# A change to a kernel

A Trainium2 kernel in raw Bass. Each change is traced through the code before it is run; then its result is given, and at the end why.

## The inputs

The reference program's inputs, by name, type and shape:

~~~text
x: float32 [3125, 256]
src: int32 [53125]
dst: int32 [53125]
edge_attr_64: float32 [53125, 64]
edge_weight: float32 [53125]
edge_weight1: float32 [53125, 1]
L0_gnn_Wq: float32 [256, 256]
L0_gnn_Wk: float32 [256, 256]
L0_gnn_Wv: float32 [256, 256]
L0_gnn_W1: float32 [64, 256]
L0_gnn_b1: float32 [256]
L0_gnn_W2: float32 [256, 8]
L0_gnn_b2: float32 [8]
L0_gnn_Wo: float32 [256, 256]
L0_gnn_bo: float32 [256]
L1_gnn_W: float32 [256, 256]
L1_gnn_b: float32 [256]
L2_gnn_W: float32 [256, 512]
L2_gnn_b: float32 [256]
L3_gnn_W: float32 [256, 256]
L3_gnn_b: float32 [256]
~~~

## The kernel

This version passes the check below. Parts that the changes do not touch are left out, as marked.

~~~python
import concourse.bass as bass
from concourse import mybir
from contextlib import ExitStack
F32 = mybir.dt.float32
I32 = mybir.dt.int32
BF16 = mybir.dt.bfloat16
F16 = mybir.dt.float16
ALU = mybir.AluOpType
ACT = mybir.ActivationFunctionType
AX = mybir.AxisListType
P = 128
N = 3125
D = 256
FC = D // P
E = 53125
HEADS = 8
HD = D // HEADS
FE = 64
TG = 8
EG = TG * P
NG = -(-E // EG)
NG += NG % 2
EP = NG * EG
NT = NG * TG
PJ = EP // P
NB = -(-N // P)
NP = NB * P
NA = NP + P
LAG = 3
LOOPED = NG // 2 - LAG
BIG = 1.0e30
XW = HEADS + 2
EPS = 1e-5
SW = 32
ST = 7
STRIPS = 2 * NG
PER_BLOCK = P // SW
SC = NB * SW
SET_BLOCKS = 5
SETS = NB // SET_BLOCKS
SPLIT_BANK = 512 // SW
PASS_SCORE, PASS_VALUE, PASS_GCN1, PASS_GCN2, PASS_SAGE, PASS_SG1, PASS_SG2, PASS_SG3 = range(8)
HOPS = [PASS_VALUE, PASS_GCN1, PASS_GCN2, PASS_SAGE, PASS_SG1, PASS_SG2, PASS_SG3]
TABLED = [PASS_VALUE, PASS_GCN1, PASS_GCN2, PASS_SG3]
SUMMED = [PASS_VALUE, PASS_GCN1, PASS_GCN2, PASS_SAGE]
BUILDS = [PASS_GCN2, PASS_SAGE]
COUNTED = [PASS_SG1, PASS_SG2, PASS_SG3]
DENSE = {PASS_VALUE: 0, PASS_GCN2: 1, PASS_SAGE: 3, PASS_SG3: 4}
TURNED = [PASS_VALUE, PASS_GCN2, PASS_SG3]
def gnn_program(nc, a, out):
    ctx = ExitStack()
    with ctx:
        def sb(name, shape, dt=F32):
            return ctx.enter_context(nc.sbuf_tensor(name, shape, dt))
        def sem(name):
            return ctx.enter_context(nc.semaphore(name))
        def dram(name, shape):
            return nc.dram_tensor(name, shape, F32).ap()
# ... lines 59 to 62 left out
        counts = nc.dram_tensor("counts", [STRIPS // PER_BLOCK, P, NB, P], BF16).ap()
# ... lines 64 to 168 left out
        def parts_of(hi_mid, lo):
            v = [hi_mid[:, 0:NB * D], hi_mid[:, NB * D:2 * NB * D], lo]
            return [t.rearrange("p (b f) -> p b f", b=NB) for t in v]
        parts = [parts_of(accb, gathb[:, 0:NB * D]), parts_of(hfb, gathb[:, NB * D:2 * NB * D])]
        banks = ctx.enter_context(nc.psum_tensor("banks", [P, 8, 512], F32))
        B_ROWS, B_TURN = 6, 7
        Q_BANKS = [4, 5, 0, 1]
        def part(first, width):
            return gathf[:, first:first + width]
# ... lines 178 to 302 left out
        N_LOADS = 23
        STAGES = ["scores", "tails_f", "chain_f", "tails_b", "chain_b", "shifted"]
        PHASE = {name: v + 1 for v, name in enumerate(STAGES)}
        block = ctx.enter_context(nc.Block())
        def hop_no(q):
            return HOPS.index(q)
        def blocks_before(q, only=HOPS):
            return NB * sum(1 for p in only if p < q)
        def choose_path(eng, windows_path, any_order_path):
            eng.wait_ge(path_known, 1)
            fits = eng.value_load(path_i[0:1, 0:1], min_val=0, max_val=1)
            with eng.If(fits == 1):
                windows_path()
            with eng.Else():
                any_order_path()
        def gathered(eng, k, half, i, n):
            eng.wait_ge(gath_done[k][half], i * (8 * TG) + 8 * TG * (NG // 2 * n + 1))
        def each_group(eng, body):
            with eng.Fori(0, NG // 2) as i:
                for k in range(2):
                    body(i * 2 + k, k, i)
        def each_block_pair(eng, body):
            with eng.Fori(0, NB // 2) as i:
                for k in range(2):
                    body(i * 2 + k, k, i)
            for b in range(NB // 2 * 2, NB):
                body(b, b % 2, b // 2)
        def store_block(eng, q, b, n):
            done = blocks_before(q, TABLED)
            eng.wait_ge(tab_ready, b + (done + 2))
            dst = out if q == PASS_SG3 else table[q + 1]
            eng.dma_start(dst[bass.ds(b * P, n), :], tab_row[0:n, :]).then_inc(tab_stored, 16)
            eng.wait_ge(tab_stored, b * 16 + (16 * done + 16))
            eng.sem_inc(tab_free, 1)
        def odd_block_pairs(eng, t0, body):
            with eng.Fori(0, NB // 2) as i:
                for k in range(2):
                    body(i * 2 + k, (t0 + k) % 2, i)
            for b in range(NB // 2 * 2, NB):
                body(b, (t0 + b) % 2, b // 2)
# ... lines 343 to 347 left out
            def w_view(t):
                return t.rearrange("(c p) f -> p c f", p=P)
            def load_xt(b, k):
                sp.wait_ge(qkv_done, b + 1)
                sp.dma_start(xst[:, k, :, :], a["x_t"].rearrange("(c p) n -> p c n", p=P)[:, :, bass.ds(b * P, P)]
                             ).then_inc(xt_in[k], 16)
# ... lines 354 to 374 left out
            def store_qkv(b, k):
                sp.wait_ge(qkv_act, b + 3)
                for n, to in enumerate((q_table, k_table, v_table)):
                    sp.dma_start(to[bass.ds(b * P, P), :], qkv_out[:, k, n * D:(n + 1) * D]).then_inc(qkv_stored[k], 16)
            def free_qkv(k, i):
                sp.wait_ge(qkv_stored[k], i * 48 + 48)
                sp.sem_inc(qkv_free, 1)
# ... lines 382 to 430 left out
                def score_io(g, k, i):
                    first = sp.value_load(base_i[0:1, bass.ds(g, 1)], min_val=0, max_val=NA - P)
                    sp.wait_ge(qk_done, g * 4 + 4)
                    sp.dma_start(dst_row[:, k, :], a["dst_rows"][bass.ds(g, 1), :].partition_broadcast(P)).then_inc(dst_in[k], 16)
                    sp.dma_start(q_win[:, k, :], q_table[bass.ds(first, P), :]).then_inc(qwin_done[k], 16)
                    sp.wait_ge(hid_done, g * 4 + 4)
                    sp.dma_start(ef[:, k, :], a["ef_t"][:, bass.ds(g * EG, EG)]).then_inc(ef_done[k], 16)
# ... lines 438 to 449 left out
                def store_table(q, b):
                    store_block(sp, q, b, P)
# ... lines 452 to 458 left out
                def store_counts(q, m):
                    n = BUILDS.index(q) * (NG // 4)
                    sp.wait_ge(strip_out, m * PER_BLOCK + (PER_BLOCK * (n + 1) + 1))
                    sp.dma_start(counts[bass.ds(m + n, 1), :, :, :].rearrange("a p c n -> p (a c) n"), c_build).then_inc(c_stored, 16)
                    sp.wait_ge(c_stored, m * 16 + (16 * n + 16))
                    sp.sem_inc(c_free, 1)
# ... lines 465 to 479 left out
                def load_nth(t, k, b):
                    if not isinstance(t, int) or t >= 2:
                        sp.wait_ge(hop_done, t - 1)
                    sp.dma_start(c_slot[:, k, :, :], counts[bass.ds(b, 1), :, :, :].rearrange("a p c n -> p (a c) n")
                                 ).then_inc(c_in[k], 16)
# ... lines 485 to 591 left out
            def copy_qkv(b, k, i):
                act.wait_ge(qkv_done, b + 3)
                act.wait_ge(qkv_free, b + 1)
                nc.scalar.activation(qkv_out[:, k, :].rearrange("p (n f) -> p n f", n=3), banks[:, 3 * k:3 * k + 3, 0:D], ACT.Copy
                                     ).then_inc(qkv_act, 1)
# ... lines 597 to 621 left out
                def score_copies(g, k, i):
                    for u in range(4):
                        half, c = u // 2, u % 2
                        act.wait_ge(hid_done, g * 4 + (u + 9))
                        act.wait_ge(s_done, g * 2 + (half + 1))
                        nc.scalar.activation(hid[:, u, :], banks[:, 2 + u % 2, :], ACT.Relu, bias=b1c[:, c:c + 1]
                                             ).then_inc(hid_evac, 1)
                each_group(act, score_copies)
                act.wait_ge(phase, PHASE["shifted"])
                nc.scalar.activation(s_run, s_run, ACT.Exp).then_inc(exps_done, 1)
                def root(dst, src, done, biased=False):
                    if biased:
                        nc.scalar.activation(dst, src, ACT.Sqrt, bias=eps[:, :]).then_inc(done, 1)
                    else:
                        nc.scalar.activation(dst, src, ACT.Sqrt).then_inc(done, 1)
                def scale(j, b):
                    return node[:, j, bass.ds(b, 1)]
                def x_block(b):
                    return x_rows[:, bass.ds(b, 1), :].rearrange("p a d -> p (a d)")
                def stage_block(q, b):
                    done = blocks_before(q)
                    groups = min(2 * (b + LAG), NG) if isinstance(b, int) else b * 2 + 2 * LAG
                    act.wait_ge(evac_done, groups + (NG * hop_no(q) + 2))
                    act.wait_ge(pe_a, b + (done + 1))
                    if q == PASS_VALUE:
                        nc.scalar.activation(den_stage[:, :], den[:, bass.ds(b * P, P)], ACT.Copy)
                    if q == PASS_SAGE:
                        nc.scalar.activation(x_stage[:, :].unsqueeze(1), x_rows[:, bass.ds(b, 1), :], ACT.Copy)
                    nc.scalar.activation(stage[:, :, :], acc[:, :, bass.ds(b * P, P)], ACT.Copy).then_inc(staged, 1)
                    if q == PASS_VALUE:
                        act.wait_ge(deg_done, b + 1)
                        root(dstd[:, :], blk_sc[:, 16:17], dstd_done)
                def turn_block(q, b):
                    if q in DENSE:
                        bank_sem = pe_a if q == PASS_SAGE else pe_b
                        before = blocks_before(q) + 1 if q == PASS_SAGE else blocks_before(q, TURNED)
                        act.wait_ge(bank_sem, b + (before + 1))
                        nc.scalar.activation(turned[:, :, :], banks[:, B_TURN, 0:D].rearrange("p (c n) -> p c n", c=FC), ACT.Copy
                                             ).then_inc(turn_done, 1)
                def finish_block(q, b):
                    if q in DENSE:
                        act.wait_ge(var_done, b + (blocks_before(q, DENSE) + 1))
                        root(std[:, :], mv[:, 1:2], std_done, biased=True)
                    if q == PASS_SAGE:
                        act.wait_ge(x_done, b + (blocks_before(q, SUMMED) + 1))
                        nc.scalar.activation(h_rows[:, bass.ds(b, 1), :].rearrange("p a d -> p (a d)"), x_block(b), ACT.Copy,
                                             scale=scale(NORM, b)).then_inc(u_ready, 1)
                        return
                    act.wait_ge(tab_free, b + (blocks_before(q, TABLED) + 1))
                    act.wait_ge(x_done, b + (blocks_before(q, SUMMED) + 1))
                    if q == PASS_VALUE:
                        nc.scalar.activation(tab_row[:, :], x_block(b), ACT.Copy, scale=scale(DINV, b)).then_inc(tab_ready, 1)
                    elif q == PASS_GCN1:
                        nc.scalar.activation(tab_row[:, :], rows[:, :], ACT.Copy, scale=scale(DINV, b)).then_inc(tab_ready, 1)
                    else:
                        nc.scalar.activation(tab_row[:, :], x_block(b), ACT.Copy).then_inc(tab_ready, 1)
                def strip_copy(q, i, k):
                    n = BUILDS.index(q) * NG
                    act.wait_ge(strip_done, i * 2 + (n + k + 2))
                    act.wait_ge(c_free, i // 2 + (BUILDS.index(q) * (NG // 4) + 1))
                    at = i % 2 * (2 * SW) + k * SW
                    nc.scalar.activation(c_build[:, 0:SPLIT_BANK, bass.ds(at, SW)],
                                         banks[:, 2, :].rearrange("p (c n) -> p c n", n=SW), ACT.Copy)
                    nc.scalar.activation(c_build[:, SPLIT_BANK:NB, bass.ds(at, SW)],
                                         banks[:, 5, 0:SC - 512].rearrange("p (c n) -> p c n", n=SW), ACT.Copy).then_inc(strip_out, 1)
                for q in SUMMED:
                    if q in BUILDS:
                        with act.Fori(0, LAG) as i:
                            for k in range(2):
                                strip_copy(q, i, k)
                    with act.Fori(LAG, NG // 2) as i:
                        stage_block(q, i - LAG)
                        if q in BUILDS:
                            strip_copy(q, i, 0)
                        turn_block(q, i - LAG)
                        if q in BUILDS:
                            strip_copy(q, i, 1)
                        finish_block(q, i - LAG)
                    for b in range(LOOPED, NB):
                        stage_block(q, b)
                        turn_block(q, b)
                        finish_block(q, b)
                    if q == PASS_GCN1:
                        act.wait_ge(norm_ready, 1)
                        root(node[:, NORM2, :], node[:, OUTDEG, :], norm_root)
                def split(stage_no, b, src, to, factor=None):
                    hi, mid, _ = parts[to]
                    n = stage_no * NB
                    kw = {} if factor is None else {"scale": factor}
                    if factor is not None:
                        act.wait_ge(lo_done, b + n)
                        nc.scalar.activation(tab_row[:, :], src, ACT.Copy, **kw)
                    nc.scalar.activation(hi[:, bass.ds(b, 1), :].rearrange("p a d -> p (a d)"), src, ACT.Copy, **kw).then_inc(hi_done, 1)
                def middle(stage_no, b, to, rest):
                    act.wait_ge(rest1, b + (stage_no * NB + 1))
                    nc.scalar.activation(parts[to][1][:, bass.ds(b, 1), :].rearrange("p a d -> p (a d)"), rest, ACT.Copy
                                         ).then_inc(mid_done, 1)
                act.wait_ge(evac_done, NG * len(SUMMED) + 2)
                act.wait_ge(u_ready, NB)
                act.wait_ge(staged, NB * len(SUMMED))
                act.wait_ge(pe_a, NB * len(SUMMED) + 1)
                def h_block(b):
                    return h_rows[:, bass.ds(b, 1), :].rearrange("p a d -> p (a d)")
                split(0, 0, h_block(0), 0)
                with act.Fori(0, NB - 1) as b:
                    split(0, b + 1, h_block(b + 1), 0)
                    middle(0, b, 0, h_block(b))
                middle(0, NB - 1, 0, h_block(NB - 1))
                for n, q in enumerate(COUNTED):
                    if q != PASS_SG3:
                        def hop_split(b, slot, i):
                            act.wait_ge(hop_done, b + (NB * n + 1))
                            split(n + 1, b, banks[:, slot, 0:D], (n + 1) % 2, scale(NORM2, b))
                            act.wait_ge(hi_done, b + (NB * (n + 1) + 1))
                            act.sem_inc(hop_act, 1)
                            middle(n + 1, b, (n + 1) % 2, ysum[:, :])
                        odd_block_pairs(act, NB * n, hop_split)
                    else:
                        with act.Fori(0, NB) as b:
                            turn_block(q, b)
                            finish_block(q, b)
            choose_path(act, windows_path, any_order_path)
        @block.tensor
        def _(pe):
            for s, n in ((qkv_done, 2), (grp_done, 2), (half_read, 2), (hist_done, 2), (qk_done, 8), (hid_done, 8), (s_done, 2),
                         (pe_a, 1), (strip_done, 1)):
                pe.sem_inc(s, n)
            pe.wait_ge(w_in, 48)
            def qkv(b, k, i):
                pe.wait_ge(xt_in[k], i * 16 + 16)
                pe.wait_ge(qkv_act, b + 1)
                for n in range(3):
                    for c in range(FC):
                        last = nc.tensor.matmul(banks[:, 3 * k + n, 0:D], xst[:, k, c, :], w_qkv[:, c, n * D:(n + 1) * D],
                                                start=(c == 0), stop=(c == FC - 1))
                last.then_inc(qkv_done, 1)
            each_block_pair(pe, qkv)
            pe.wait_ge(qkv_act, NB + 2)
            pe.wait_ge(setup_done, 1)
            nc.tensor.transpose(banks[0:1, 7, 0:P], part_f[:, :], ident[:, :])
            nc.tensor.transpose(banks[0:1, 7, P:2 * P], broken[:, 0:1], ident[:, :]).then_inc(pe_small, 1)
            def any_order_path():
                pe.sem_inc(g_mlp, 1)
                with pe.Fori(0, NT) as t:
                    pe.wait_ge(g_ef_in, t * 16 + 16)
                    pe.wait_ge(g_relu, t + 1)
                    for c in range(FC):
                        last = nc.tensor.matmul(banks[:, 0, c * P:(c + 1) * P], w1[:, c * P:(c + 1) * P], g_ef, start=True, stop=True)
                    last.then_inc(g_hid, 1)
                    pe.wait_ge(g_relu, t + 2)
                    pe.wait_ge(g_scored, t + 1)
                    for c in range(FC):
                        last = nc.tensor.matmul(banks[:, 1, 0:HEADS], g_hidden[:, c, :], w2[:, c, :], start=(c == 0), stop=(c == FC - 1))
                    last.then_inc(g_mlp, 1)
                def g_product(n, q):
                    with pe.Fori(0, NB) as b:
                        pe.wait_ge(g_rows, b + (NB * n + 1))
                        for c in range(FC):
                            nc.tensor.transpose(banks[:, 5, c * P:(c + 1) * P], rows[:, c * P:(c + 1) * P], ident[:, :])
                        for c in range(FC):
                            last = nc.tensor.transpose(banks[:, 5, D + c * P:D + (c + 1) * P], x_stage[:, c * P:(c + 1) * P], ident[:, :])
                        last.then_inc(g_turned, 1)
                        pe.wait_ge(g_feat, b + (NB * n + 1))
                        if q == PASS_SAGE:
                            for c in range(FC):
                                nc.tensor.matmul(banks[:, 6, 0:D], turned[:, c, :], w_lin[:, 2, c, :], start=(c == 0), stop=False)
                            for c in range(FC):
                                last = nc.tensor.matmul(banks[:, 6, 0:D], stage[:, c, :], w_lin[:, 3, c, :], start=False, stop=(c == FC - 1))
                        else:
                            for c in range(FC):
                                last = nc.tensor.matmul(banks[:, 6, 0:D], turned[:, c, :], w_lin[:, DENSE[q], c, :],
                                                        start=(c == 0), stop=(c == FC - 1))
                        last.then_inc(g_prod, 1)
                pe.wait_ge(g_zeroed, 1)
                for n, q in enumerate(HOPS):
                    wide = D + XW + 1 if q == PASS_VALUE else D
                    with pe.Fori(0, SETS) as s:
                        pe.wait_ge(g_evac, s + (SETS * n + 1))
                        for j in range(SET_BLOCKS):
                            nc.tensor.matmul(banks[:, j, 0:wide], zero_b[:, :], g_zero[:, 0:wide], start=True, stop=False)
                        with pe.Fori(0, NT) as t:
                            pe.wait_ge(g_msg, s * NT + t + (SETS * NT * n + 1))
                            for j in range(SET_BLOCKS):
                                last = nc.tensor.matmul(banks[:, j, 0:D], g_onehot[:, 0, j, :], g_rows_w, start=False, stop=False,
                                                        skip_group_check=True)
                                if q == PASS_VALUE:
                                    nc.tensor.matmul(banks[:, j, D:D + XW], g_onehot[:, 0, j, :], xcol[:, 0, 0, :], start=False, stop=False,
                                                     skip_group_check=True)
                                    last = nc.tensor.matmul(banks[:, j, D + XW:D + XW + 1], g_onehot[:, 1, j, :], xcol[:, 0, 0, HEADS:HEADS + 1],
                                                            start=False, stop=False, skip_group_check=True)
                            last.then_inc(g_used, 1)
                        for j in range(SET_BLOCKS):
                            last = nc.tensor.matmul(banks[:, j, 0:wide], zero_b[:, :], g_zero[:, 0:wide], start=False, stop=True)
                        last.then_inc(g_closed, 1)
                    if q in DENSE:
                        g_product(list(DENSE).index(q), q)
            def windows_path():
                def scores(g, k, i):
                    def hidden(half):
                        for c in range(2):
                            u = half * 2 + c
                            pe.wait_ge(hid_evac, g * 4 + (u + 7))
                            nc.tensor.matmul(banks[:, 2 + u % 2, :], w1[:, c * P:(c + 1) * P],
                                             ef[:, k, half * 512:half * 512 + 512], start=True, stop=True).then_inc(hid_done, 1)
                    def mlp_scores(half):
                        pe.wait_ge(hid_evac, g * 4 + (half * 2 + 10))
                        for t in range(4):
                            for c in range(2):
                                col = (half * 4 + t) * HEADS
                                last = nc.tensor.matmul(banks[:, 6, col:col + HEADS], hid[:, half * 2 + c, t * P:(t + 1) * P],
                                                        w2[:, c, :], start=(c == 0), stop=(c == 1))
                        last.then_inc(s_done, 1)
                    def q_rows(pair):
                        pe.wait_ge(qk_read, g * 4 + (pair + 5))
                        for t in range(2):
                            tile = pair * 2 + t
                            last = nc.tensor.matmul(banks[:, Q_BANKS[pair], t * D:(t + 1) * D], oht[:, k, tile * P:(tile + 1) * P],
                                                    q_win[:, k, :], start=True, stop=True)
                        last.then_inc(qk_done, 1)
                    pe.wait_ge(ef_done[k], i * 16 + 16)
                    hidden(0)
                    hidden(1)
                    pe.wait_ge(oh_ready, g + 1)
                    pe.wait_ge(qwin_done[k], i * 16 + 16)
                    q_rows(0)
                    q_rows(1)
                    pe.wait_ge(s_read, g + 1)
                    mlp_scores(0)
                    mlp_scores(1)
                    q_rows(2)
                    q_rows(3)
                each_group(pe, scores)
                for n in range(2):
                    pe.wait_ge(phase, PHASE["tails_f" if n == 0 else "tails_b"])
                    nc.tensor.transpose(banks[0:HEADS, 7, 0:P], carry[:, 2 * n, :], ident[:, :]).then_inc(pe_small, 1)
                    pe.wait_ge(phase, PHASE["chain_f" if n == 0 else "chain_b"])
                    nc.tensor.transpose(banks[:, 7, P:P + HEADS], tails[:, 2 * n + 1, :], ident[0:HEADS, 0:HEADS]).then_inc(pe_small, 1)
                def group_sums(q, g, k, i):
                    h = hop_no(q)
                    pe.wait_ge(oh_ready, g + (NG * q + 1))
                    pe.wait_ge(evac_done, g + (NG * h + 1))
                    for t in range(TG):
                        half, t_half = t // (TG // 2), t % (TG // 2)
                        if t_half == 0 and q == PASS_VALUE:
                            pe.wait_ge(msg_ready, g * 2 + (half + 1))
                        elif t_half == 0:
                            gathered(pe, k, half, i, SUMMED.index(q) + 1)
                        for c in range(FC):
                            last = nc.tensor.matmul(banks[:, 3 * k + c, 0:P], row_slot[:, k, t, c * P:(c + 1) * P], onehot[:, k, t, :],
                                                    start=(t == 0), stop=(t == TG - 1))
                        if q == PASS_VALUE:
                            last = nc.tensor.matmul(banks[0:XW, 3 * k + 2, 0:P], xcol[:, k, t, :], onehot[:, k, t, :],
                                                    start=(t == 0), stop=(t == TG - 1))
                        if t == TG // 2 - 1:
                            last.then_inc(half_read, 1)
                    last.then_inc(grp_done, 1)
                    if q == PASS_GCN1:
                        pe.wait_ge(hist_oh, g + 1)
                        for t in range(TG):
                            last = nc.tensor.matmul(banks[:, 2, 0:32], oh_lo[:, k, t, :], oh_hi[:, k, t, :], start=False, stop=False,
                                                    skip_group_check=True)
                        last.then_inc(hist_done, 1)
                def turn_rows(q, b):
                    done = blocks_before(q)
                    pe.wait_ge(staged, b + (done + 1))
                    pe.wait_ge(blk_done, b + (done + 1))
                    if q == PASS_VALUE:
                        pe.sem_inc(pe_step, 1)
                        nc.tensor.transpose(banks[:, B_ROWS, D:D + XW], den_stage[:, :], ident[0:XW, 0:XW])
                    for c in range(FC):
                        if q == PASS_SAGE:
                            nc.tensor.transpose(banks[:, B_TURN, c * P:(c + 1) * P], x_stage[:, c * P:(c + 1) * P], ident[:, :])
                    for c in range(FC):
                        if q == PASS_SAGE:
                            last = nc.tensor.matmul(banks[:, B_ROWS, 0:D], stage[:, c, :], w_lin[:, 2, c, :],
                                                    start=(c == 0), stop=(c == FC - 1))
                        else:
                            last = nc.tensor.transpose(banks[:, B_ROWS, c * P:(c + 1) * P], stage[:, c, :], ident[:, :])
                    last.then_inc(pe_a, 1)
                def turn_back(q, b):
                    if q in TURNED:
                        pe.wait_ge(rows_done, b + (blocks_before(q, TURNED) + 1))
                        for c in range(FC):
                            last = nc.tensor.transpose(banks[:, B_TURN, c * P:(c + 1) * P], rows[:, c * P:(c + 1) * P], ident[:, :])
                        last.then_inc(pe_b, 1)
                def product(q, b):
                    if q in DENSE:
                        pe.wait_ge(turn_done, b + (blocks_before(q, DENSE) + 1))
                        if q == PASS_SAGE:
                            pe.wait_ge(rows_done_sage, b + 1)
                        for c in range(FC):
                            last = nc.tensor.matmul(banks[:, B_ROWS, 0:D], turned[:, c, :], w_lin[:, DENSE[q], c, :],
                                                    start=(c == 0), stop=(c == FC - 1))
                        last.then_inc(pe_c, 1)
                def strip(q, i, k):
                    n = BUILDS.index(q) * NG
                    pe.wait_ge(oh_strip, i * 2 + (n + k + 1))
                    pe.wait_ge(strip_out, i * 2 + (n + k + 1))
                    for t in range(ST):
                        nc.tensor.matmul(banks[:, 2, :], oh_src[:, t, :], oh_key[:, t, 0:512], start=(t == 0), stop=(t == ST - 1))
                        last = nc.tensor.matmul(banks[:, 5, 0:SC - 512], oh_src[:, t, :], oh_key[:, t, 512:SC],
                                                start=(t == 0), stop=(t == ST - 1))
                    last.then_inc(strip_done, 1)
                for q in SUMMED:
                    if q == PASS_GCN1:
                        nc.tensor.matmul(banks[:, 2, 0:32], zero_b[:, :], zero_b[:, 0:32], start=True, stop=False)
                    with pe.Fori(0, LAG) as i:
                        for k in range(2):
                            group_sums(q, i * 2 + k, k, i)
                            if q in BUILDS:
                                strip(q, i, k)
                    with pe.Fori(LAG, NG // 2) as i:
                        group_sums(q, i * 2, 0, i)
                        turn_rows(q, i - LAG)
                        if q in BUILDS:
                            strip(q, i, 0)
                        group_sums(q, i * 2 + 1, 1, i)
                        turn_back(q, i - LAG)
                        product(q, i - LAG)
                        if q in BUILDS:
                            strip(q, i, 1)
                    if q == PASS_GCN1:
                        nc.tensor.matmul(banks[:, 2, 0:32], zero_b[:, :], zero_b[:, 0:32], start=False, stop=True
                                         ).then_inc(hist_done, 1)
                    for b in range(LOOPED, NB):
                        turn_rows(q, b)
                        turn_back(q, b)
                        product(q, b)
                for n, q in enumerate(COUNTED):
                    def counted(b, slot, i, first):
                        t = NB * n
                        pe.wait_ge(c_in[slot], (i * 16 + (t // 2 * 16 + 16)) if slot == t % 2 or t % 2 == 0 else (i * 16 + (t // 2 * 16 + 32)))
                        pe.wait_ge(hop_dve, b + (t + 1))
                        if q != PASS_SG3:
                            pe.wait_ge(hop_act, b + (t + 1))
                        else:
                            pe.wait_ge(hop_act, 2 * NB + 2)
                        for c in range(NB):
                            if first:
                                pe.wait_ge(lo_done, NB * n + c + 1)
                            for j in range(3):
                                last = nc.tensor.matmul(banks[:, slot, 0:D], c_slot[:, slot, c, :], parts[n % 2][j][:, c, :],
                                                        start=(c == 0 and j == 0), stop=(c == NB - 1 and j == 2))
                        last.then_inc(hop_done, 1)
                    counted(0, (NB * n) % 2, 0, True)
                    if q == PASS_SG3:
                        counted(1, (NB * n + 1) % 2, 0, False)
                        turn_back(q, 0)
                        product(q, 0)
                    else:
                        counted(1, (NB * n + 1) % 2, 0, False)
                    with pe.Fori(1, NB // 2) as i:
                        for k in range(2):
                            counted(i * 2 + k, (NB * n + k) % 2, i, False)
                            if q == PASS_SG3:
                                turn_back(q, i * 2 + (k - 1))
                                product(q, i * 2 + (k - 1))
                    counted(NB - 1, (NB * n) % 2, NB // 2, False)
                    if q == PASS_SG3:
                        for b in (NB - 2, NB - 1):
                            turn_back(q, b)
                            product(q, b)
            choose_path(pe, windows_path, any_order_path)
        @block.vector
        def _(dve):
            class Chain:
                def __init__(self, counted):
                    self.counted, self.at, self.n = counted, 0, 0
                def link(self, ins):
                    self.n += 1
                    ins.then_inc(self.counted, 1)
                    dve.wait_ge(self.counted, self.at + self.n)
                def enter(self, at):
                    self.at, self.n = at, 0
                def leave(self):
                    n, self.n = self.n, 0
                    return n
            def chain_total(c):
                c.enter(c.at + c.n)
                return c.at
            LINKS = {PASS_VALUE: 12, PASS_GCN1: 0, PASS_GCN2: 5, PASS_SAGE: 4, PASS_SG1: 0, PASS_SG2: 0, PASS_SG3: 4}
            chain = Chain(link_sem)
            link = chain.link
            def advance(name):
                dve.wait_ge(phase, PHASE[name])
            for s, n in ((evac_done, 2), (qk_read, 8), (s_read, 1), (red_done, 8), (blk_done, 1), (hop_dve, 2)):
                dve.sem_inc(s, n)
            dve.wait_ge(consts_done, 2)
            dve.wait_ge(loaded, 16 * N_LOADS)
            nc.vector.memset(zero_b[:, :], 0.0)
            nc.vector.memset(eps[:, :], EPS)
            nc.vector.memset(xcol[:, :, :, HEADS:HEADS + 1], 1.0)
            nc.vector.tensor_copy(part_f[:, :], part_i[:, :])
            link(nc.vector.tensor_copy(iota_f[:, :], iota_i[:, :]))
            nc.vector.tensor_scalar(ident[:, :], iota_f[:, :], part_f[:, :], None, ALU.is_equal)
            nc.vector.tensor_tensor(rel[:, :, :], dst_i[:, :].rearrange("p (g t) -> p g t", g=NG),
                                    base_i[:, :].unsqueeze(2).to_broadcast([P, NG, TG]), ALU.subtract)
            nc.vector.tensor_scalar(win_node[:, :], base_i[:, :], part_f[:, :], None, ALU.add)
            lo_i = gathf[:, 0:NT].bitcast(I32)
            hi_i = gathf[:, NT:2 * NT].bitcast(I32)
            nc.vector.tensor_scalar(lo_i, edge_t[:, 0, :], P - 1, None, ALU.bitwise_and)
            link(nc.vector.tensor_scalar(hi_i, edge_t[:, 0, :], 7, None, ALU.arith_shift_right))
            nc.vector.tensor_copy(src_lo[:, :], lo_i)
            link(nc.vector.tensor_copy(src_hi[:, :], hi_i))
            link(nc.vector.tensor_scalar(part_f[:, :], part_f[:, :], float(SW), None, ALU.mult))
            link(nc.vector.tensor_scalar(last_lt, last_i, part_f[:, :], None, ALU.is_lt))
            link(nc.vector.tensor_reduce(part_f[:, :], last_lt, AX.X, ALU.add))
            link(nc.vector.tensor_scalar(part_f[:, :], part_f[:, :], float(NT - ST), None, ALU.min))
            V0 = nc.vector
            def count_broken(width, *steps):
                for step in steps:
                    link(step(check[:, 0:width]))
                link(V0.tensor_reduce(broken[:, 1:2], check[:, 0:width], AX.X, ALU.add))
                link(V0.tensor_tensor(broken[:, 0:1], broken[:, 0:1], broken[:, 1:2], ALU.add))
            link(V0.tensor_copy(broken[:, 0:1], part_i[:, :]))
# ... lines 1037 to 1055 left out
            V = nc.vector
            weights = {PASS_GCN1: ew, PASS_GCN2: ew, PASS_SAGE: ew1}
            def row(t, b):
                return t[:, bass.ds(b, 1), :].rearrange("p a d -> p (a d)")
# ... lines 1060 to 1101 left out
                def all_blocks(j):
                    return node[:, j, :].unsqueeze(2).to_broadcast([P, NB, D])
# ... lines 1104 to 1212 left out
                def make_onehot(q, g, k):
                    w = weights.get(q)
                    for t in range(TG):
                        r = rel[:, bass.ds(g, 1), t:t + 1].rearrange("p a b -> p (a b)")
                        if w is None:
                            last = nc.vector.tensor_scalar(onehot[:, k, t, :], iota_f[:, :], r, None, ALU.is_equal)
                        else:
                            last = nc.vector.tensor_scalar(onehot[:, k, t, :], iota_f[:, :], r,
                                                           w[:, bass.ds(g * TG + t, 1)], ALU.is_equal, ALU.mult)
                    last.then_inc(oh_ready, 1)
                def score_prepare(g, k, i):
                    dve.wait_ge(qk_done, g * 4 + 4)
                    dve.wait_ge(dst_in[k], i * 16 + 16)
                    nc.vector.tensor_scalar(oht[:, k, :], dst_row[:, k, :], win_node[:, bass.ds(g, 1)], None, ALU.is_equal
                                            ).then_inc(oh_ready, 1)
# ... lines 1228 to 1261 left out
                def to_mask(m):
                    link(nc.vector.tensor_scalar(m, m, BIG, -BIG, ALU.mult, ALU.add))
# ... lines 1264 to 1274 left out
                def scan_heads(dst, src, mask, back, initial):
                    for h in range(HEADS):
                        d, s, m = dst[:, :, h], src[:, :, h], mask
                        if back:
                            d, s, m = d[:, ::-1], s[:, ::-1], m[:, ::-1]
                        last = nc.vector.tensor_tensor_scan(d, m, s, -BIG if initial is None else initial[:, h:h + 1], ALU.add, ALU.max)
                    link(last)
# ... lines 1282 to 1320 left out
                def add_sums(q, g, k):
                    h = hop_no(q)
                    first = dve.value_load(base_i[0:1, bass.ds(g, 1)], min_val=0, max_val=NA - P)
                    dve.wait_ge(grp_done, g + (NG * h + 3))
                    dve.wait_ge(evac_done, g + (NG * h + 2))
                    win = acc[:, :, bass.ds(first, P)]
                    if q == PASS_VALUE:
                        dw = den[:, bass.ds(first, P)]
                        nc.vector.tensor_tensor(dw, dw, banks[0:XW, 3 * k + 2, 0:P], ALU.add)
                    nc.vector.tensor_tensor(win, win, banks[:, 3 * k:3 * k + 2, 0:P], ALU.add).then_inc(evac_done, 1)
                def rows_step(q, b, slot=None):
                    def per_node(j):
                        return node[:, j, bass.ds(b, 1)]
# ... lines 1334 to 1375 left out
                def bias_step(q, b):
                    x_b = row(x_rows, b)
                    if q == PASS_VALUE:
                        link(V.tensor_tensor(pre_b[:, :], x_b, bias[:, 0, :], ALU.add))
                    elif q == PASS_GCN2:
                        link(V.tensor_tensor(pre_b[:, :], x_b, bias[:, 1, :], ALU.add))
                    elif q == PASS_SAGE:
                        dve.wait_ge(rows_done_sage, b + 1)
                        link(V.tensor_tensor(pre_b[:, :], rows[:, :], bias[:, 2, :], ALU.add))
# ... lines 1385 to 1387 left out
                    def per_node(j):
                        return node[:, j, bass.ds(b, 1)]
# ... lines 1390 to 1492 left out
                def rest_step(stage_no, b, whole, rest, to):
                    dve.wait_ge(hi_done, b + (stage_no * NB + 1))
                    V.tensor_tensor(rest, whole, row(parts[to][0], b), ALU.subtract).then_inc(rest1, 1)
                def low_step(stage_no, b, rest, to):
                    dve.wait_ge(mid_done, b + (stage_no * NB + 1))
                    V.tensor_tensor(row(parts[to][2], b), rest, row(parts[to][1], b), ALU.subtract).then_inc(lo_done, 1)
# ... lines 1499 to 1506 left out
                        def hop_rows(b, slot, i):
                            dve.wait_ge(hop_act, b + (NB * n + 3))
                            rows_step(q, b, slot)
                            rest_step(n + 1, b, tab_row[:, :], ysum[:, :], (n + 1) % 2)
                            low_step(n + 1, b, ysum[:, :], (n + 1) % 2)
# ... lines 1512 to 1525 left out
def kernel(**inputs):
# ... lines 1527 to 1531 left out
    def padded(v, fill, rows):
        v = np.asarray(v)
        o = np.full((rows,) + v.shape[1:], fill, v.dtype)
        o[:v.shape[0]] = v
        return o
    def tiles(v):
        return v.reshape(NG, P, TG).transpose(1, 0, 2).reshape(P, NT)
# ... lines 1539 to 1559 left out
    a = {k: nc.dram_tensor("in_" + k, v.shape, mybir.dt.from_np(v.dtype), kind="ExternalInput").ap()
         for k, v in arrays.items()}
    out = nc.dram_tensor("out", [N, D], F32, kind="ExternalOutput").ap()
# ... lines 1563 to 1566 left out
~~~

## The check

Each version is built for the chip and then run in the instruction-level simulator with its race detector on. The run must end, and the outputs must be finite and agree with the reference within bounds. A version can fail by a data race, a semaphore race, a deadlock, NaN or inf, wrong values, a read of memory that it has not written, or a refusal by the build. The simulator fills memory that was never written with NaN and refuses most reads of bytes that still belong to an earlier tile.

## Change 1, to the kernel above

~~~diff
--- before.py
+++ after.py
@@ -833,7 +833,7 @@
                         last.then_inc(s_done, 1)
                     def q_rows(pair):
                         pe.wait_ge(qk_read, g * 4 + (pair + 5))
-                        for t in range(2):
+                        for t in range(1):
                             tile = pair * 2 + t
                             last = nc.tensor.matmul(banks[:, Q_BANKS[pair], t * D:(t + 1) * D], oht[:, k, tile * P:(tile + 1) * P],
                                                     q_win[:, k, :], start=True, stop=True)
~~~

### Trace

1. The diff has one hunk, in `q_rows(pair)` inside the tensor engine's `scores`. `for t in range(2)` becomes `for t in range(1)`. It touches the writes to `banks[:, Q_BANKS[pair], t * D:(t + 1) * D]` (banks 4, 5, 0, 1), the reads of `oht` and `q_win`, and the instruction that carries `.then_inc(qk_done, 1)`.

2. Do the counts on `qk_done` change? `last.then_inc(qk_done, 1)` stands after the loop, so each pair still gives one increment, now on the t = 0 matmul. The initial increment is 8, and group g adds 4. At g = 0, `dve.wait_ge(qk_done, g * 4 + 4)` asks for 4 against 8. At g = 1 it asks for 8, and at g = NG - 1 (NG = 52) it asks for 208 against 8 + 4·51 = 212 from earlier groups. `sp.wait_ge(qk_done, g * 4 + 4)` uses the same numbers. No wait loses its increment, so no hang comes from here.

3. Is the completion signal still sound for `oht` and `q_win`? The Trainium skill's TensorE page states that matmuls start and complete in program order. The increment sits on the pair's only matmul, and nothing of the pair follows it. `pe.wait_ge(qk_read, g * 4 + (pair + 5))` still guards the bank before the write: at g = 0, pair 0 it asks for 5 against the initial 8, and pair 3 asks for 8. The write side is as ordered as before, and narrower.

4. Which tiles get q rows now? TG = 8 and each group has four pairs. Formerly pair 0 wrote tile 0 to bank 4 columns 0:256 and tile 1 to bank 4 columns 256:512. Pair 1 wrote tiles 2 and 3 to bank 5, pair 2 tiles 4 and 5 to bank 0, and pair 3 tiles 6 and 7 to bank 1. Now `tile = pair * 2 + t` gives only 0, 2, 4, 6, all in columns 0:256. Tiles 1, 3, 5, 7 have no matmul anywhere in `scores`. This repeats for every group, middle and last included.

5. Does anything else fill columns 256:512 of banks 4, 5, 0, 1 before the first score group? The earlier writer is `qkv`, with `banks[:, 3 * k + n, 0:D]`: k = 0 covers banks 0, 1, 2 and k = 1 covers banks 3, 4, 5, always columns 0:256. The two setup transposes go to `banks[0:1, 7, 0:P]` and `banks[0:1, 7, P:2 * P]`. `hidden` uses banks 2 and 3 (`2 + u % 2`), and `mlp_scores` uses bank 6. None reaches the upper halves.

6. Could a start flag write them? `start=True` on the t = 0 matmul clears bits over the whole 2 KiB bank. The PSUM page of the Trainium skill says that only bits are cleared and the bytes not written keep their old data. The upper half therefore stays in its initial state.

7. Later writers to bank 5 columns 256:512 exist: `g_product` with `banks[:, 5, D + c * P:...]`, which belongs to the any-order path, and `strip` with `banks[:, 5, 0:SC - 512]`, where NB = 25, SC = 800 and the range is 0:288. `strip` runs in GCN2 and SAGE, after the scores. Neither helps group 0.

8. Are the odd tiles consumed? The lines that read the q banks are left out (1228 to 1261, `score_finish` among them). The printed frame gives eight tiles per group: `oht[:, k, tile * P:(tile + 1) * P]` is prepared for the group, `mlp_scores` writes scores for `half * 4 + t` over all eight tiles, and NT = NG * TG covers every edge. Each edge's attention score needs its q row, and q rows are produced only here. The vector engine's reader after `qk_done` must thus take columns 256:512 for tiles 1, 3, 5, 7. No printed line removes that consumer, and the change is on the producer alone.

9. What does that read find? At group 0, pair 0, columns 256:512 of bank 4 have never been written, so the simulator holds NaN there. The q·k product for tile 1 takes them directly.

10. Operand legality: the remaining matmul has the same shapes, [128, 128] by [128, 256] into 1 KiB of one bank. The build has nothing new to refuse.

11. Weighing: semaphores, hazards and legality hold. The certain fault, on every schedule of the windows path, is the first vector read of the upper half of bank 4 in group 0, which no instruction has written. The forecast is a read of never-written memory, with NaN as the close alternative label.

Verdict before the run: it reads memory that it has not written, or goes out of bounds (chance of passing: 2 in 100).

### Result

The version read memory that it had not written, or went out of bounds.

~~~text
RuntimeError: Attempt to read data for psum tensor banks (id: 1) accessed memory that's partially uninitialized
~~~

## Why change 1 failed

Another version passed the same check. Against the failing version:

~~~diff
--- before.py
+++ after.py
@@ -825,7 +825,7 @@
                                              ef[:, k, half * 512:half * 512 + 512], start=True, stop=True).then_inc(hid_done, 1)
                     def mlp_scores(half):
                         pe.wait_ge(hid_evac, g * 4 + (half * 2 + 10))
-                        for t in range(4):
+                        for t in [0,1,2,3,0,1,2,3]:
                             for c in range(2):
                                 col = (half * 4 + t) * HEADS
                                 last = nc.tensor.matmul(banks[:, 6, col:col + HEADS], hid[:, half * 2 + c, t * P:(t + 1) * P],
@@ -833,7 +833,7 @@
                         last.then_inc(s_done, 1)
                     def q_rows(pair):
                         pe.wait_ge(qk_read, g * 4 + (pair + 5))
-                        for t in range(1):
+                        for t in range(2):
                             tile = pair * 2 + t
                             last = nc.tensor.matmul(banks[:, Q_BANKS[pair], t * D:(t + 1) * D], oht[:, k, tile * P:(tile + 1) * P],
                                                     q_win[:, k, :], start=True, stop=True)
~~~

In the failing version `for t in range(1)` leaves each `q_rows(pair)` with one matmul, for `tile = pair * 2`, into columns 0:256 of `banks[:, Q_BANKS[pair], t * D:(t + 1) * D]`. Columns 256:512 of banks 4, 5, 0 and 1 get no q rows. Before group 0, `qkv` wrote `0:D` of banks 0 to 5, so those upper halves are unwritten. `last.then_inc(qk_done, 1)` still fires once per pair, so the vector engine's reader proceeds and reads a range of which half was written. This fits "partially uninitialized" on tensor `banks`. The message names neither bank nor reader, and the reading lines are left out; likely it is the q·k product of group 0, pair 0, in bank 4.

`range(2)` in `q_rows` restores tiles 1, 3, 5 and 7 and the upper halves, which is a cure.

The rule comes from the check's text and the message: PSUM that was never written must as a rule not be read. On a chip nothing would object. The PSUM page says `first_mm` clears bits and not data, and that data persists across kernels, so the odd tiles' scores would use stale contents and come out wrong (not run).

The trace in hindsight. The forecast was right. Steps 4, 5 and 9 decided it: tiles 0, 2, 4 and 6 only, no earlier writer of columns 256:512, and a read of them in group 0. Step 4 is false where it says "Tiles 1, 3, 5, 7 have no matmul anywhere in `scores`": `mlp_scores` has matmuls for tiles `half * 4 + t`, which are all eight; it is the q-row matmul that they lack. Step 8 rested on left-out lines for the reader and inferred it from the eight-tile frame. The result settles that some instruction does read the unwritten part, and that the read itself is refused before NaN is reported. The recounted numbers hold: NG = 52, the wait at g = 51 is 208 against 212, and SC - 512 = 288.

To carry over. When a loop that fills a PSUM bank is shortened while its semaphore increment stays outside the loop, check which columns each reader takes and whether any other instruction has written them before the first read.
